# Graph message-passing layer with residual update and row normalisation

A Trainium2 kernel in raw Bass, and a series of changes to it. Each change is traced through the code, then its result is given.

The kernel updates nodes in groups of 2048 and destination-sorted edges in groups of 512; each engine runs five peeled groups and then a loop of four groups per trip. SP loads node rows and edge lists into four-slot rings, Pool gathers the edges' end rows and later scatters the updated rows, and first sorts the edges if they are unsorted. The tensor engine transposes rows into PSUM and multiplies them with weights split into high and low parts, while the scalar engine copies, applies ReLU and normalises some blocks. The vector engine makes low parts, adds residuals, takes statistics, sums messages with a scan and normalises the other blocks. Counting semaphores such as `turn_copied`, `low_made`, `z_done` and `edge_pre_done` order all engines by group number.

## The inputs

The reference program's inputs, by name, type and shape:

~~~text
x: float32 [100000, 128]
src: int32 [25000]
dst: int32 [25000]
L0_gnn_msg_w1: float32 [256, 128]
L0_gnn_msg_b1: float32 [128]
L0_gnn_msg_w2: float32 [128, 128]
L0_gnn_msg_b2: float32 [128]
L0_gnn_upd_w1: float32 [256, 128]
L0_gnn_upd_b1: float32 [128]
L0_gnn_upd_w2: float32 [128, 128]
L0_gnn_upd_b2: float32 [128]
~~~

## The kernel

This version passes the check below.

~~~python
from contextlib import ExitStack
import numpy as np
import concourse.bass as bass
from concourse import mybir
ALU = mybir.AluOpType
ACT = mybir.ActivationFunctionType
F32 = mybir.dt.float32
F32R = mybir.dt.float32r
BF16 = mybir.dt.bfloat16
I32 = mybir.dt.int32
P = 128
QUAD = 4
W = QUAD * P
ROWS = 16
NODES = P * ROWS
EDGES = W
NQ = ROWS // QUAD
RING = 4
PEEL = 5
EPS = 1e-5
TURNS = {0: 0, 1: 1, 2: 2, "src": 3, "dst": 4, 3: 5}
N_TURNS = len(TURNS)
LOWS = {0: 0, 1: 1, 2: 2, "src": 3, "dst": 4, 3: 5}
N_LOWS = len(LOWS)
OUTS = {0: 0, 1: 1, 2: 2, 3: 3, "edge": 4}
N_OUTS = len(OUTS)
BLOCKS = ROWS + QUAD
ACT_RUNS = [range(0, 3), range(3, 6), range(6, 10), range(10, 14)]
ACT_NORM = ACT_RUNS[-1].stop
DVE_RUNS = [range(14, 17), range(17, 19), range(19, 20)]
def gnn_resnorm(nc, x, src, dst, msg_w1, msg_b1, msg_w2, msg_b2, upd_w1, upd_b1, upd_w2, upd_b2, out):
    N, D = x.shape
    E = src.shape[0]
    GROUPS = -(-N // NODES)
    SHORT = GROUPS * NODES - N
    E_PAD = GROUPS * EDGES
    assert D == P and E_PAD >= E and (GROUPS - PEEL) % RING == 0 and SHORT % ROWS == 0
    LOOPS = (GROUPS - PEEL) // RING
    COLS = E_PAD // P
    PART = E_PAD // 16
    FIRST_CHECK = 2 * NODES - SHORT
    FAR = 1 << 20
    CHECKED = GROUPS - 2
    SPLIT = 10
    assert E % SPLIT == 0 and N < FAR
    src_pad = nc.dram_tensor("src_pad", [E_PAD], I32).ap()
    dst_pad = nc.dram_tensor("dst_pad", [E_PAD + 2], I32).ap()
    goes_on = nc.dram_tensor("goes_on", [E_PAD], BF16).ap()
    pairs = nc.dram_tensor("pairs", [E_PAD, 2], I32).ap()
    kept_rows = nc.dram_tensor("kept_rows", [GROUPS * P, QUAD * P], F32).ap()
    kept_index = nc.dram_tensor("kept_index", [GROUPS * P, QUAD], I32).ap()
    with ExitStack() as ctx:
        def sb(name, shape, dt=F32):
            return ctx.enter_context(nc.sbuf_tensor(name, shape, dt))
        def sem(name):
            return ctx.enter_context(nc.semaphore(name))
        def sems(name):
            return [sem(f"{name}{q}") for q in range(RING)]
        turned_ps = ctx.enter_context(nc.psum_tensor("turned_ps", [P, 2, W], F32))
        pre_ps = ctx.enter_context(nc.psum_tensor("pre_ps", [P, 2, W], F32))
        out_ps = ctx.enter_context(nc.psum_tensor("out_ps", [P, 2, W], F32))
        edge_ps = ctx.enter_context(nc.psum_tensor("edge_ps", [P, 2, W], F32))
        w_msg1, w_upd1 = sb("w_msg1", [P, 2, P]), sb("w_upd1", [P, 2, P])
        w_m = w_upd1[:, 1, :]
        HIGH, LOW = 0, 1
        msg1_parts, upd1_parts = (sb(n, [P, 2, 2, P], F32R) for n in ("msg1_parts", "upd1_parts"))
        src_parts, dst_parts, x_parts = (
            [t[:, part, half, :] for part in (HIGH, LOW)]
            for t, half in ((msg1_parts, 0), (msg1_parts, 1), (upd1_parts, 0)))
        w_msg2, w_msg2T, w_fold, w_out, ident = (
            sb(n, [P, P]) for n in ("w_msg2", "w_msg2T", "w_fold", "w_out", "ident"))
        b_h, b_msg2, b_fold, b_u, eps = (sb(n, [P, 1]) for n in ("b_h", "b_msg2", "b_fold", "b_u", "eps"))
        b_row = sb("b_row", [1, 3, P])
        b_split = sb("b_split", [1, 3, QUAD, P], BF16)
        b_parts = sb("b_parts", [3, W], BF16)
        ones = sb("ones", [3, P], BF16)
        zeros_i = sb("zeros_i", [1, P], I32)
        ends_i = sb("ends_i", [1, 2 * P], I32)
        node_x = sb("node_x", [P, RING, ROWS, P])
        node_z = sb("node_z", [P, RING, ROWS, P])
        src_i = sb("src_i", [P, RING, QUAD], I32)
        dst_i = sb("dst_i", [P, RING, QUAD + 1], I32)
        same = sb("same", [P, RING, W], BF16)
        src_x = sb("src_x", [P, RING, QUAD, P])
        dst_x = sb("dst_x", [P, RING, QUAD, P])
        edge_z = sb("edge_z", [P, RING, QUAD, P])
        out_i = sb("out_i", [P, RING, QUAD], I32)
        same_i = sb("same_i", [P, QUAD], I32)
        node_xT = sb("node_xT", [P, 2, 2, W], F32R)
        node_u = sb("node_u", [P, 2, W])
        src_xT = sb("src_xT", [P, 2, W], F32R)
        dst_xT = sb("dst_xT", [P, 2, W], F32R)
        edge_h = sb("edge_h", [P, W])
        edge_m = sb("edge_m", [P, W])
        summed = sb("summed", [P, 2, W])
        edge_pre = sb("edge_pre", [P, W])
        edge_u = sb("edge_u", [P, W])
        stats = sb("stats", [P, 2, BLOCKS, 3])
        std = sb("std", [P, BLOCKS])
        scale, shift = sb("scale", [P, 2, BLOCKS]), sb("shift", [P, 2, BLOCKS])
        all_dst, all_next, all_before = (sb(n, [P, COLS], I32) for n in ("all_dst", "all_next", "all_before"))
        all_same = sb("all_same", [P, COLS], BF16)
        ones_p = sb("ones_p", [P, 1])
        falls, falls_p = sb("falls", [P, COLS]), sb("falls_p", [P, 1])
        unsorted = sb("unsorted", [1, 1], I32)
        last_dst, checked_to, far = (sb(n, [1, GROUPS], I32) for n in ("last_dst", "checked_to", "far"))
        any_far = sb("any_far", [1, 1], I32)
        pair_in, pair_tile = sb("pair_in", [P, 2, COLS], I32), sb("pair_tile", [P, COLS, 2], I32)
        pair_col, place_col = sb("pair_col", [P, 2], I32), sb("place_col", [P, 1], I32)
        dst_f, number, places, less, equal_before = (
            sb(n, [P, COLS]) for n in ("dst_f", "number", "places", "less", "equal_before"))
        number_i, places_i = sb("number_i", [P, COLS], I32), sb("places_i", [P, COLS], I32)
        part_i, part_f = sb("part_i", [P, PART], I32), sb("part_f", [P, PART])
        part_number_i, part_number = sb("part_number_i", [P, PART], I32), sb("part_number", [P, PART])
        part_hits, part_before = sb("part_hits", [P, PART], BF16), sb("part_before", [P, PART], BF16)
        back_rows = sb("back_rows", [P, QUAD, P])
        back_i = sb("back_i", [P, QUAD], I32)
        weights_in = sem("weights_in")
        more_weights_in, before_in = sem("more_weights_in"), sem("before_in")
        waits_passed = sem("waits_passed")
        ident_made, pads_made, edges_ready = (sem(n) for n in ("ident_made", "pads_made", "edges_ready"))
        consts_made, split_made, rest_made, parts_in = (
            sem(n) for n in ("consts_made", "split_made", "rest_made", "parts_in"))
        set_pe, set_act = sem("set_pe"), sem("set_act")
        x_in, z_stored = sems("x_in"), sems("z_stored")
        src_i_in, dst_i_in, same_in = sems("src_i_in"), sems("dst_i_in"), sems("same_in")
        all_in, falls_made, falls_max, falls_added, unsorted_made = (
            sem(n) for n in ("all_in", "falls_made", "falls_max", "falls_added", "unsorted_made"))
        numbers_made, part_in, part_ready, compared, counted, places_made, placed = (
            sem(n) for n in ("numbers_made", "part_in", "part_ready", "compared", "counted", "places_made", "placed"))
        dst_f_made, number_moved, pair_loaded, col_made, apart, rewritten = (
            sem(n) for n in ("dst_f_made", "number_moved", "pair_loaded", "col_made", "apart", "rewritten"))
        in_order, all_same_made, goes_on_out = (sem(n) for n in ("in_order", "all_same_made", "goes_on_out"))
        checks_made, last_dst_in, far_made, any_far_made = (
            sem(n) for n in ("checks_made", "last_dst_in", "far_made", "any_far_made"))
        src_gathered, dst_gathered, scattered = sems("src_gathered"), sems("dst_gathered"), sems("scattered")
        turned, turn_copied = sem("turned"), sem("turn_copied")
        low_made, weights_high, weights_low = sem("low_made"), sem("weights_high"), sem("weights_low")
        pre_done, u_done = sem("pre_done"), sem("u_done")
        out_done, z_done, stats_done = sem("out_done"), sem("z_done"), sem("stats_done")
        h_pre, h_done, m_pre, m_done = (sem(n) for n in ("h_pre", "h_done", "m_pre", "m_done"))
        sum_done, edge_pre_ps, edge_pre_done, edge_u_done = (
            sem(n) for n in ("sum_done", "edge_pre_ps", "edge_pre_done", "edge_u_done"))
        same_i_done, out_i_done = sem("same_i_done"), sem("out_i_done")
        std_done, scale_done, shift_done = (sem(n) for n in ("std_done", "scale_done", "shift_done"))
        act_normed, dve_normed = sem("act_normed"), sem("dve_normed")
        back_in, back_out = sem("back_in"), sem("back_out")
        def first_node(g):
            return 0 if isinstance(g, int) and g == 0 else NODES * g - SHORT
        def use(i, r):
            return i + r // RING + 1
        def wait(eng, s, value):
            if not isinstance(value, int) or value > 0:
                eng.wait_ge(s, value)
        def wait_alone(eng, s, value):
            wait(eng, s, value)
            if not isinstance(value, int):
                eng.sem_inc(waits_passed, 1)
        def all_groups(eng, group):
            for r in range(PEEL):
                group(0, r)
            with eng.Fori(0, LOOPS) as i:
                for r in range(PEEL, PEEL + RING):
                    group(i, r)
        def block_of(q, b):
            return node_z[:, q, b, :] if b < ROWS else edge_z[:, q, b - ROWS, :]
        def whole(a):
            return a.rearrange("(p c) -> p c", p=P)
        def stores_of(q):
            return 16 * sum(1 for g in range(GROUPS) if g % RING == q) + 16 * (q == 0)
        block = ctx.enter_context(nc.Block())
        @block.sync
        def _(sp):
            def load_x(i, r):
                g, q = RING * i + r, r % RING
                wait(sp, z_done, N_OUTS * (g - RING) + OUTS[3] + 1)
                rows = x[bass.ds(first_node(g), NODES), :].rearrange("(p j) f -> p j f", j=ROWS)
                sp.dma_start(node_x[:, q], rows).then_inc(x_in[q], 16)
            def load_edges(i, r):
                load_ends(i, r)
                load_same(i, r)
            def load_ends(i, r):
                g, q = RING * i + r, r % RING
                if not isinstance(g, int) or g >= RING:
                    wait_alone(sp, src_gathered[q], 16 * QUAD * (use(i, r) - 1))
                    wait_alone(sp, dst_gathered[q], 16 * QUAD * (use(i, r) - 1))
                    sp.wait_ge(out_i_done, g - RING + 1)
                s = src_pad[bass.ds(EDGES * g, EDGES)].rearrange("(p j) -> p j", j=QUAD)
                sp.dma_start(src_i[:, q, :], s).then_inc(src_i_in[q], 16)
                d = dst_pad[bass.ds(EDGES * g + 1, EDGES)]
                d = bass.AP(d.tensor, d.offset, [[QUAD, P], [1, QUAD + 1]])
                sp.dma_start(dst_i[:, q, :], d).then_inc(dst_i_in[q], 16)
            def load_same(i, r):
                g, q = RING * i + r, r % RING
                wait_alone(sp, sum_done, g - RING + 1)
                row = goes_on[bass.ds(EDGES * g, EDGES)].rearrange("(a w) -> a w", a=1).partition_broadcast(P)
                sp.dma_start(same[:, q, :], row).then_inc(same_in[q], 16)
            def store(i, r):
                g, q = RING * i + r, r % RING
                sp.wait_ge(act_normed, g + 1)
                sp.wait_ge(dve_normed, g + 1)
                if isinstance(g, int) and g == 0:
                    full = (NODES - SHORT) // ROWS
                    for a, b in ((0, full // 8 * 8), (full // 8 * 8, full)):
                        rows = out[a * ROWS:b * ROWS, :].rearrange("(p j) f -> p j f", j=ROWS)
                        sp.dma_start(rows, node_z[a:b, q]).then_inc(z_stored[q], 16)
                    return
                rows = out[bass.ds(first_node(g), NODES), :].rearrange("(p j) f -> p j f", j=ROWS)
                sp.dma_start(rows, node_z[:, q]).then_inc(z_stored[q], 16)
            def lists(name):
                return name.rearrange("(a b) -> a b", a=SPLIT)
            sp.dma_start(lists(dst_pad[1:E + 1]), lists(dst)).then_inc(edges_ready, 16)
            sp.dma_start(lists(src_pad[0:E]), lists(src)).then_inc(edges_ready, 16)
            sp.wait_ge(pads_made, 3)
            n_pad = E_PAD - E
            sp.dma_start(dst_pad[0:1].rearrange("(a b) -> a b", a=1), ends_i[:, 0:1]).then_inc(edges_ready, 16)
            sp.dma_start(dst_pad[E + 1:].rearrange("(a b) -> a b", a=1), ends_i[:, P:P + n_pad + 1]).then_inc(edges_ready, 16)
            sp.dma_start(src_pad[E:E_PAD].rearrange("(a b) -> a b", a=1), zeros_i[:, 0:n_pad]).then_inc(edges_ready, 16)
            load_x(0, 0)
            halves = "(k p) f -> p k f"
            sp.dma_start(w_upd1[:, :, :], upd_w1.rearrange(halves, p=P)).then_inc(weights_in, 16)
            sp.wait_ge(edges_ready, 16 * 5)
            for tile, first in ((all_dst, 1), (all_next, 2)):
                sp.dma_start(tile[:, :], whole(dst_pad[first:first + E_PAD])).then_inc(all_in, 16)
            with nc.allow_non_contiguous_dma(reason="one bias in a partition"):
                sp.dma_start(b_u[:, :], upd_b1.rearrange("(p a) -> p a", a=1)).then_inc(weights_in, 16)
            sp.dma_start(b_row[:, 0, :], upd_b2.rearrange("(a f) -> a f", a=1)).then_inc(weights_in, 16)
            sp.dma_start(w_out[:, :], upd_w2).then_inc(weights_in, 16)
            sp.dma_start(w_msg1[:, :, :], msg_w1.rearrange(halves, p=P)).then_inc(more_weights_in, 16)
            sp.dma_start(w_msg2[:, :], msg_w2).then_inc(more_weights_in, 16)
            for tile, array in ((b_h, msg_b1), (b_msg2, msg_b2)):
                with nc.allow_non_contiguous_dma(reason="one bias in a partition"):
                    sp.dma_start(tile[:, :], array.rearrange("(p a) -> p a", a=1)).then_inc(more_weights_in, 16)
            sp.wait_ge(in_order, 1)
            load_ends(0, 0)
            sp.dma_start(all_before[:, :], whole(dst_pad[0:E_PAD])).then_inc(before_in, 16)
            sp.wait_ge(split_made, 3)
            for k in range(3):
                sp.dma_start(b_parts[k:k + 1, :], b_split[:, k, :, :].rearrange("a q f -> a (q f)")).then_inc(parts_in, 16)
            load_ends(0, 1)
            load_x(0, 1)
            sp.wait_ge(all_same_made, 1)
            sp.dma_start(whole(goes_on), all_same[:, :]).then_inc(goes_on_out, 16)
            with nc.allow_non_contiguous_dma(reason="one destination a group"):
                sp.dma_start(last_dst[:, :], dst_pad[1:E_PAD + 1].rearrange("(a g w) -> a g w", a=1, w=EDGES)[:, :, EDGES - 1]).then_inc(last_dst_in, 16)
            sp.wait_ge(goes_on_out, 16)
            load_same(0, 0)
            load_same(0, 1)
            for r in range(2, PEEL):
                sp.wait_ge(dst_gathered[r - 2], 16 * QUAD)
                load_x(0, r)
                load_edges(0, r)
            store(0, 0)
            with sp.Fori(0, LOOPS) as i:
                for r in range(PEEL, PEEL + RING):
                    load_x(i, r)
                    load_edges(i, r)
                    store(i, r - RING)
            for g in range(GROUPS - RING, GROUPS):
                store(0, g)
            for q in range(RING):
                sp.wait_ge(z_stored[q], stores_of(q))
        @block.tensor
        def _(pe):
            def turn(i, r, what):
                g, q = RING * i + r, r % RING
                order, bank = N_TURNS * g + TURNS[what], TURNS[what] % 2
                rows = {"src": src_x, "dst": dst_x}.get(what, node_x)
                first = 0 if what in ("src", "dst") else QUAD * what
                if what == "src":
                    pe.wait_ge(src_gathered[q], 16 * QUAD * use(i, r))
                elif what == "dst":
                    pe.wait_ge(dst_gathered[q], 16 * QUAD * use(i, r))
                elif what == 0:
                    pe.wait_ge(x_in[q], 16 * use(i, r))
                wait(pe, turn_copied, order - 1)
                before = next(w for w in TURNS if TURNS[w] == (TURNS[what] - 2) % N_TURNS)
                wait(pe, low_made, N_LOWS * (g - (TURNS[what] < 2)) + LOWS[before] + 1)
                for j in range(QUAD):
                    t = pe.transpose(turned_ps[:, bank, j * P:(j + 1) * P], rows[:, q, first + j, :], ident[:, :])
                t.then_inc(turned, 1)
            def product(to, weight, xT, start=True, stop=True, low_ready=lambda: None):
                pe.matmul(to, weight[LOW], xT[:, HIGH, :], start=start, stop=False)
                pe.matmul(to, weight[HIGH], xT[:, HIGH, :], start=False, stop=False)
                low_ready()
                return pe.matmul(to, weight[HIGH], xT[:, LOW, :], start=False, stop=stop)
            def node_pre(i, r, k):
                g = RING * i + r
                pe.wait_ge(turn_copied, N_TURNS * g + TURNS[k] + 1)
                wait(pe, u_done, NQ * g + k - 1)
                product(pre_ps[:, k % 2, :], x_parts, node_xT[:, k % 2],
                        low_ready=lambda: pe.wait_ge(low_made, N_LOWS * g + LOWS[k] + 1)).then_inc(pre_done, 1)
            def rows_out(i, r, what):
                g = RING * i + r
                order, bank = N_OUTS * g + OUTS[what], (r * N_OUTS + OUTS[what]) % 2
                wait(pe, z_done, order - 1)
                pe.matmul(out_ps[:, bank, :], ones[:, :], b_parts[:, :], start=True, stop=False, skip_group_check=True)
                if what == "edge":
                    pe.wait_ge(edge_u_done, g + 1)
                    u = edge_u
                else:
                    pe.wait_ge(u_done, NQ * g + what + 1)
                    u = node_u[:, what % 2, :]
                for j in range(QUAD):
                    y = pe.matmul(out_ps[:, bank, j * P:(j + 1) * P], u[:, j * P:(j + 1) * P], w_out[:, :],
                                  start=False, stop=(j == QUAD - 1), skip_group_check=True)
                y.then_inc(out_done, 1)
            def ends_pre(i, r):
                g = RING * i + r
                pe.wait_ge(turn_copied, N_TURNS * g + TURNS["dst"] + 1)
                wait(pe, edge_pre_done, g)
                product(edge_ps[:, 0, :], src_parts, src_xT, stop=False,
                        low_ready=lambda: pe.wait_ge(low_made, N_LOWS * g + LOWS["src"] + 1))
                product(edge_ps[:, 0, :], dst_parts, dst_xT, start=False,
                        low_ready=lambda: pe.wait_ge(low_made, N_LOWS * g + LOWS["dst"] + 1)).then_inc(h_pre, 1)
            def message(i, r):
                g = RING * i + r
                pe.wait_ge(h_done, g + 1)
                wait(pe, m_done, g)
                pe.matmul(edge_ps[:, 1, :], w_fold[:, :], edge_h[:, :], start=True, stop=True).then_inc(m_pre, 1)
            def destination_pre(i, r):
                product(edge_ps[:, 0, :], x_parts, dst_xT).then_inc(edge_pre_ps, 1)
            def group(i, r):
                before = (i, r - 1)
                turn(i, r, 0)
                if r:
                    rows_out(*before, 3)
                turn(i, r, 1)
                node_pre(i, r, 0)
                turn(i, r, 2)
                if r:
                    rows_out(*before, "edge")
                node_pre(i, r, 1)
                rows_out(i, r, 0)
                turn(i, r, "src")
                turn(i, r, "dst")
                node_pre(i, r, 2)
                rows_out(i, r, 1)
                ends_pre(i, r)
                turn(i, r, 3)
                rows_out(i, r, 2)
                message(i, r)
                node_pre(i, r, 3)
                destination_pre(i, r)
            pe.wait_ge(falls_max, 1)
            pe.wait_ge(numbers_made, 1)
            pe.matmul(out_ps[0:1, 1, 0:1], falls_p[:, :], ones_p[:, :], start=True, stop=True).then_inc(falls_added, 1)
            pe.wait_ge(ident_made, 2)
            pe.wait_ge(weights_in, 16 * 4)
            pe.wait_ge(more_weights_in, 16 * 4)
            pe.transpose(edge_ps[:, 0, 0:P], w_msg2[:, :], ident[:, :]).then_inc(set_pe, 1)
            pe.wait_ge(set_act, 1)
            pe.matmul(edge_ps[:, 1, 0:P], w_msg2T[:, :], w_m, start=True, stop=True)
            pe.matmul(edge_ps[:, 1, P:P + 1], w_m, b_msg2[:, :], start=True, stop=True).then_inc(set_pe, 1)
            pe.wait_ge(set_act, 3)
            pe.wait_ge(consts_made, 2)
            pe.wait_ge(unsorted_made, 1)
            pe.wait_ge(parts_in, 16 * 3)
            pe.wait_ge(weights_high, 2)
            pe.wait_ge(weights_low, 2)
            all_groups(pe, group)
            rows_out(0, GROUPS - 1, 3)
            rows_out(0, GROUPS - 1, "edge")
        @block.scalar
        def _(act):
            def copy_turned(i, r, what):
                g = RING * i + r
                order, bank = N_TURNS * g + TURNS[what], TURNS[what] % 2
                act.wait_ge(turned, order + 1)
                if what == "src":
                    wait(act, h_pre, g)
                    to = src_xT[:, HIGH, :]
                elif what == "dst":
                    wait(act, edge_pre_ps, g)
                    to = dst_xT[:, HIGH, :]
                else:
                    wait(act, pre_done, NQ * g + what - 1)
                    to = node_xT[:, what % 2, HIGH, :]
                act.activation(to, turned_ps[:, bank, :], ACT.Copy).then_inc(turn_copied, 1)
            def node_relu(i, r, k):
                g = RING * i + r
                act.wait_ge(pre_done, NQ * g + k + 1)
                wait(act, out_done, N_OUTS * g + OUTS[k - 2] + 1 if k >= 2 else N_OUTS * (g - 1) + OUTS[k + 2] + 1)
                act.activation(node_u[:, k % 2, :], pre_ps[:, k % 2, :], ACT.Relu, bias=b_u[:, :]).then_inc(u_done, 1)
            def edge_relu(i, r):
                g = RING * i + r
                act.wait_ge(edge_pre_done, g + 1)
                wait(act, out_done, N_OUTS * (g - 1) + OUTS["edge"] + 1)
                act.activation(edge_u[:, :], edge_pre[:, :], ACT.Relu, bias=b_u[:, :]).then_inc(edge_u_done, 1)
            def deviation(i, r):
                g = RING * i + r
                act.wait_ge(stats_done, N_OUTS * (g + 1))
                wait(act, scale_done, g)
                act.activation(std[:, :], stats[:, r % 2, :, 2], ACT.Sqrt, bias=eps[:, :], scale=1.0 / P).then_inc(std_done, 1)
            def normalise(i, r, blocks, last=False):
                g, q = RING * i + r, r % RING
                act.wait_ge(shift_done, g + 1)
                for b in blocks:
                    z = block_of(q, b)
                    n = act.activation(z, z, ACT.Identity, bias=shift[:, r % 2, b:b + 1], scale=scale[:, r % 2, b:b + 1])
                if last:
                    n.then_inc(act_normed, 1)
            def ends_relu(i, r):
                g = RING * i + r
                act.wait_ge(h_pre, g + 1)
                wait(act, m_pre, g)
                act.activation(edge_h[:, :].rearrange("f (p j) -> f j p", j=QUAD),
                               edge_ps[:, 0, :].rearrange("f (j p) -> f j p", j=QUAD), ACT.Relu,
                               bias=b_h[:, :]).then_inc(h_done, 1)
            def message_bias(i, r):
                g = RING * i + r
                act.wait_ge(m_pre, g + 1)
                wait(act, sum_done, g)
                act.activation(edge_m[:, :], edge_ps[:, 1, :], ACT.Identity, bias=b_fold[:, :]).then_inc(m_done, 1)
            def group(i, r):
                before, twice_before = (i, r - 1), (i, r - 2)
                copy_turned(i, r, 0)
                copy_turned(i, r, 1)
                if r:
                    edge_relu(*before)
                node_relu(i, r, 0)
                copy_turned(i, r, 2)
                if r > 1:
                    normalise(*twice_before, ACT_RUNS[2])
                node_relu(i, r, 1)
                if r:
                    deviation(*before)
                copy_turned(i, r, "src")
                copy_turned(i, r, "dst")
                if r > 1:
                    normalise(*twice_before, ACT_RUNS[3], last=True)
                node_relu(i, r, 2)
                if r:
                    normalise(*before, ACT_RUNS[0])
                ends_relu(i, r)
                copy_turned(i, r, 3)
                if r:
                    normalise(*before, ACT_RUNS[1])
                message_bias(i, r)
                node_relu(i, r, 3)
            act.wait_ge(weights_in, 16 * 4)
            act.activation(upd1_parts[:, HIGH], w_upd1[:, :, :], ACT.Copy).then_inc(weights_high, 1)
            act.wait_ge(more_weights_in, 16 * 4)
            act.activation(msg1_parts[:, HIGH], w_msg1[:, :, :], ACT.Copy).then_inc(weights_high, 1)
            act.wait_ge(set_pe, 1)
            act.activation(w_msg2T[:, :], edge_ps[:, 0, 0:P], ACT.Copy).then_inc(set_act, 1)
            act.wait_ge(set_pe, 2)
            act.activation(w_fold[:, :], edge_ps[:, 1, 0:P], ACT.Copy).then_inc(set_act, 1)
            act.activation(b_fold[:, :], edge_ps[:, 1, P:P + 1], ACT.Copy).then_inc(set_act, 1)
            act.wait_ge(set_act, 3)
            act.wait_ge(consts_made, 2)
            all_groups(act, group)
            edge_relu(0, GROUPS - 1)
            for run in ACT_RUNS[2:]:
                normalise(0, GROUPS - 2, run, last=run is ACT_RUNS[-1])
            deviation(0, GROUPS - 1)
            normalise(0, GROUPS - 1, range(0, ACT_NORM), last=True)
        @block.vector
        def _(dve):
            def low_part(i, r, what):
                g = RING * i + r
                bank = TURNS[what] % 2
                to = {"src": src_xT, "dst": dst_xT}[what] if what in ("src", "dst") else node_xT[:, what % 2]
                dve.wait_ge(turn_copied, N_TURNS * g + TURNS[what] + 1)
                dve.tensor_tensor(to[:, LOW, :], turned_ps[:, bank, :], to[:, HIGH, :], ALU.subtract).then_inc(low_made, 1)
            def residual(i, r, what, between=lambda: None):
                g, q = RING * i + r, r % RING
                order, bank = N_OUTS * g + OUTS[what], (r * N_OUTS + OUTS[what]) % 2
                if what == "edge":
                    if not isinstance(g, int) or g >= RING:
                        dve.wait_ge(scattered[q], 16 * QUAD * (use(i, r) - 1))
                    z, rows, b0 = edge_z[:, q], dst_x[:, q], ROWS
                else:
                    if what == 0 and (not isinstance(g, int) or g >= RING):
                        dve.wait_ge(z_stored[q], 16 * (use(i, r) - 1) + 16 * (q == 0))
                    b0 = QUAD * what
                    z, rows = node_z[:, q, b0:b0 + QUAD, :], node_x[:, q, b0:b0 + QUAD, :]
                dve.wait_ge(out_done, order + 1)
                dve.tensor_tensor(z, out_ps[:, bank, :].rearrange("p (j f) -> p j f", j=QUAD), rows, ALU.add).then_inc(z_done, 1)
                between()
                dve.wait_ge(z_done, order + 1)
                for j in range(0, QUAD, 2):
                    s = dve.bn_stats(stats[:, r % 2, b0 + j:b0 + j + 2, :].rearrange("p b s -> p (b s)"),
                                     z[:, j:j + 2, :].rearrange("p b f -> p f b"))
                s.then_inc(stats_done, 1)
            def inverse_deviation(i, r):
                g = RING * i + r
                dve.wait_ge(std_done, g + 1)
                wait(dve, act_normed, g - 1)
                dve.reciprocal(scale[:, r % 2, :], std[:, :]).then_inc(scale_done, 1)
            def shifts(i, r):
                g = RING * i + r
                dve.wait_ge(scale_done, g + 1)
                dve.scalar_tensor_tensor(shift[:, r % 2, :], stats[:, r % 2, :, 1], -1.0, scale[:, r % 2, :], ALU.mult, ALU.mult).then_inc(shift_done, 1)
            def normalise(i, r, blocks, last=False):
                g, q = RING * i + r, r % RING
                dve.wait_ge(shift_done, g + 1)
                for b in blocks:
                    z = block_of(q, b)
                    n = dve.tensor_scalar(z, z, scale[:, r % 2, b:b + 1], shift[:, r % 2, b:b + 1], ALU.mult, ALU.add)
                if last:
                    n.then_inc(dve_normed, 1)
            def same_as_next(i, r):
                g, q = RING * i + r, r % RING
                dve.wait_ge(dst_i_in[q], 16 * use(i, r))
                dve.tensor_tensor(same_i[:, :], dst_i[:, q, 0:QUAD], dst_i[:, q, 1:], ALU.is_equal).then_inc(same_i_done, 1)
            def scatter_index(i, r):
                g, q = RING * i + r, r % RING
                dve.wait_ge(same_i_done, g + 1)
                dve.scalar_tensor_tensor(out_i[:, q, :], same_i[:, :], float(FAR), dst_i[:, q, 0:QUAD],
                                         ALU.mult, ALU.add).then_inc(out_i_done, 1)
            def sum_edges(i, r):
                g = RING * i + r
                dve.wait_ge(m_done, g + 1)
                dve.wait_ge(same_in[r % RING], 16 * use(i, r))
                first = isinstance(g, int) and g == 0
                wait(dve, sum_done, g)
                dve.tensor_tensor_scan(summed[:, r % 2, :], same[:, r % RING, :], edge_m[:, :],
                                       0.0 if first else summed[:, (r - 1) % 2, W - 1:W],
                                       ALU.mult, ALU.add).then_inc(sum_done, 1)
            def edge_update(i, r):
                g = RING * i + r
                dve.wait_ge(edge_pre_ps, g + 1)
                dve.wait_ge(sum_done, g + 1)
                wait(dve, edge_u_done, g)
                dve.tensor_tensor(edge_pre[:, :].rearrange("f (j p) -> f j p", j=QUAD),
                                  edge_ps[:, 0, :].rearrange("f (j p) -> f j p", j=QUAD),
                                  summed[:, r % 2, :].rearrange("f (p j) -> f j p", j=QUAD),
                                  ALU.add).then_inc(edge_pre_done, 1)
            def group(i, r):
                before = (i, r - 1)
                low_part(i, r, 0)
                if r:
                    edge_update(*before)
                    residual(*before, 3)
                low_part(i, r, 1)
                if r:
                    residual(*before, "edge", lambda: same_as_next(*before))
                    scatter_index(*before)
                low_part(i, r, 2)
                residual(i, r, 0)
                low_part(i, r, "src")
                if r:
                    inverse_deviation(*before)
                    shifts(*before)
                low_part(i, r, "dst")
                residual(i, r, 1, lambda: normalise(*before, DVE_RUNS[0]) if r else None)
                low_part(i, r, 3)
                residual(i, r, 2, lambda: normalise(*before, DVE_RUNS[1]) if r else None)
                sum_edges(i, r)
                if r:
                    normalise(*before, DVE_RUNS[2], last=True)
            def order_edges():
                dve.memset(ones_p[:, :], 1.0).then_inc(numbers_made, 1)
                dve.wait_ge(all_in, 16 * 2)
                dve.tensor_tensor(falls[:, :], all_dst[:, :], all_next[:, :], ALU.is_gt).then_inc(falls_made, 1)
                dve.wait_ge(falls_made, 1)
                dve.tensor_reduce(falls_p[:, :], falls[:, :], mybir.AxisListType.X, ALU.max).then_inc(falls_max, 1)
                dve.wait_ge(falls_added, 1)
                dve.tensor_copy(unsorted[:, :], out_ps[0:1, 1, 0:1]).then_inc(unsorted_made, 1)
                dve.wait_ge(unsorted_made, 1)
                with dve.If(dve.value_load(unsorted[:, :]) > 0):
                    count_places()
                with dve.Else():
                    dve.sem_inc(waits_passed, 1)
            def mark_sums():
                dve.wait_ge(in_order, 1)
                dve.wait_ge(before_in, 16)
                dve.tensor_tensor(all_same[:, :], all_dst[:, :], all_before[:, :], ALU.is_equal).then_inc(all_same_made, 1)
            def mark_far():
                dve.wait_ge(last_dst_in, 16)
                dve.wait_ge(checks_made, 1)
                dve.tensor_tensor(far[:, :], last_dst[:, :], checked_to[:, :], ALU.is_ge).then_inc(far_made, 1)
                dve.wait_ge(far_made, 1)
                dve.tensor_reduce(any_far[:, :], far[:, 0:CHECKED], mybir.AxisListType.X, ALU.max).then_inc(any_far_made, 1)
            def count_places():
                dve.wait_ge(checks_made, 3)
                dve.tensor_copy(dst_f[:, :], all_dst[:, :]).then_inc(dst_f_made, 1)
                dve.tensor_copy(number[:, :], number_i[:, :]).then_inc(dst_f_made, 1)
                dve.tensor_copy(part_number[:, :], part_number_i[:, :]).then_inc(dst_f_made, 1)
                dve.memset(places[:, :], 0.0).then_inc(dst_f_made, 1)
                dve.wait_ge(dst_f_made, 4)
                with dve.Fori(0, E_PAD // PART) as part:
                    dve.wait_ge(part_in, 16 * part + 16)
                    dve.tensor_copy(part_f[:, :], part_i[:, :]).then_inc(part_ready, 1)
                    wait_alone(dve, part_ready, part + 1)
                    with dve.Fori(0, COLS) as c:
                        edge, at = dst_f[:, bass.ds(c, 1)], number[:, bass.ds(c, 1)]
                        dve.tensor_scalar(part_hits[:, :], part_f[:, :], edge, None, ALU.is_lt, ALU.add,
                                          accum_out=less[:, bass.ds(c, 1)]).then_inc(compared, 1)
                        dve.tensor_scalar(part_before[:, :], part_number[:, :], at, None, ALU.is_lt).then_inc(compared, 1)
                        dve.wait_ge(compared, part * (3 * COLS) + 3 * c + 2)
                        dve.scalar_tensor_tensor(part_hits[:, :], part_f[:, :], edge, part_before[:, :], ALU.is_equal,
                                                 ALU.mult, accum_out=equal_before[:, bass.ds(c, 1)]).then_inc(compared, 1)
                        dve.wait_ge(compared, part * (3 * COLS) + 3 * c + 3)
                    dve.tensor_tensor(places[:, :], places[:, :], less[:, :], ALU.add).then_inc(counted, 1)
                    dve.wait_ge(counted, part * 3 + 1)
                    dve.tensor_tensor(places[:, :], places[:, :], equal_before[:, :], ALU.add).then_inc(counted, 1)
                    dve.tensor_scalar(number[:, :], number[:, :], float(-PART), None, ALU.add).then_inc(counted, 1)
                    dve.wait_ge(counted, part * 3 + 3)
                dve.tensor_copy(places_i[:, :], places[:, :]).then_inc(placed, 1)
            dve.memset(ones[:, :], 1.0).then_inc(consts_made, 1)
            dve.memset(eps[:, :], EPS).then_inc(consts_made, 1)
            order_edges()
            for whole_w, parts, loaded in ((w_upd1, upd1_parts, weights_in), (w_msg1, msg1_parts, more_weights_in)):
                dve.wait_ge(loaded, 16 * 4)
                dve.wait_ge(weights_high, 1 if parts is upd1_parts else 2)
                dve.tensor_tensor(parts[:, LOW], whole_w[:, :, :], parts[:, HIGH], ALU.subtract).then_inc(weights_low, 1)
            dve.wait_ge(weights_in, 16 * 4)
            for k in range(3):
                part = b_row[:, k:k + 1, :]
                if k:
                    dve.wait_ge(rest_made, k)
                for j in range(QUAD):
                    c = dve.tensor_copy(b_split[:, k, j:j + 1, :], part)
                c.then_inc(split_made, 1)
                if k < 2:
                    dve.wait_ge(split_made, k + 1)
                    dve.tensor_tensor(b_row[:, k + 1:k + 2, :], part, b_split[:, k, 0:1, :], ALU.subtract).then_inc(rest_made, 1)
            mark_sums()
            mark_far()
            all_groups(dve, group)
            last = (0, GROUPS - 1)
            edge_update(*last)
            residual(*last, 3)
            residual(*last, "edge", lambda: same_as_next(*last))
            scatter_index(*last)
            inverse_deviation(*last)
            shifts(*last)
            normalise(*last, range(ACT_NORM, BLOCKS), last=True)
        @block.gpsimd
        def _(pool):
            def gather(i, r):
                g, q = RING * i + r, r % RING
                pool.wait_ge(src_i_in[q], 16 * use(i, r))
                wait_alone(pool, turned, N_TURNS * (g - RING) + TURNS["src"] + 1)
                for j in range(QUAD):
                    pool.indirect_dma_start(src_x[:, q, j, :], None, x[:, :],
                                            bass.IndirectOffsetOnAxis(ap=src_i[:, q, j:j + 1], axis=0),
                                            bounds_check=N - 1, oob_is_err=False).then_inc(src_gathered[q], 16)
                pool.wait_ge(dst_i_in[q], 16 * use(i, r))
                wait_alone(pool, z_done, N_OUTS * (g - RING) + OUTS["edge"] + 1)
                for j in range(QUAD):
                    pool.indirect_dma_start(dst_x[:, q, j, :], None, x[:, :],
                                            bass.IndirectOffsetOnAxis(ap=dst_i[:, q, j:j + 1], axis=0),
                                            bounds_check=N - 1, oob_is_err=False).then_inc(dst_gathered[q], 16)
            def scatter(q, rows, index, done):
                for j in range(QUAD):
                    pool.indirect_dma_start(out[:, :], bass.IndirectOffsetOnAxis(ap=index[:, j:j + 1], axis=0),
                                            rows[:, j, :], None,
                                            bounds_check=N - 1, oob_is_err=False).then_inc(done, 16)
            def edge_rows_made(g):
                wait_alone(pool, act_normed, g + 1)
                wait_alone(pool, dve_normed, g + 1)
                wait_alone(pool, out_i_done, g + 1)
            def nodes_stored(i, r):
                q = r % RING
                wait_alone(pool, z_stored[q], 16 * use(i, r) + 16 * (q == 0))
            def near(g):
                return pool.value_load(far[:, bass.ds(g, 1)]) < 1
            def scatter_if_stored(i, r):
                g, q = RING * i + r, r % RING
                edge_rows_made(g)
                nodes_stored(i, r + 1)
                with pool.If(near(g)):
                    scatter(q, edge_z[:, q], out_i[:, q], scattered[q])
                with pool.Else():
                    rows = kept_rows[bass.ds(P * g, P), :].rearrange("p (j f) -> p j f", j=QUAD)
                    pool.dma_start(rows, edge_z[:, q]).then_inc(scattered[q], 16 * (QUAD - 1))
                    pool.dma_start(kept_index[bass.ds(P * g, P), :], out_i[:, q]).then_inc(scattered[q], 16)
            def group(i, r):
                gather(i, r)
                scatter_if_stored(i, r - PEEL)
            def place_edges():
                pool.iota(number_i[:, :], [[1, COLS]], base=0, channel_multiplier=COLS).then_inc(checks_made, 1)
                pool.iota(part_number_i[:, :], [[1, PART]], base=0, channel_multiplier=0).then_inc(checks_made, 1)
                with pool.Fori(0, E_PAD // PART) as part:
                    row = dst_pad[bass.ds(PART * part + 1, PART)].rearrange("(a w) -> a w", a=1).partition_broadcast(P)
                    pool.dma_start(part_i[:, :], row).then_inc(part_in, 16)
                    wait_alone(pool, part_ready, part + 1)
                pool.dma_start(pair_in[:, 0, :], whole(src_pad)).then_inc(pair_loaded, 16)
                pool.dma_start(pair_in[:, 1, :], whole(dst_pad[1:E_PAD + 1])).then_inc(pair_loaded, 16)
                pool.wait_ge(pair_loaded, 32)
                pool.wait_ge(placed, 1)
                with pool.Fori(0, COLS) as c:
                    pool.tensor_copy(pair_col[:, :], pair_in[:, :, bass.ds(c, 1)].rearrange("p k a -> p (k a)")).then_inc(col_made, 1)
                    pool.tensor_copy(place_col[:, :], places_i[:, bass.ds(c, 1)]).then_inc(col_made, 1)
                    wait_alone(pool, col_made, 2 * c + 2)
                    pool.indirect_dma_start(pairs[:, :], bass.IndirectOffsetOnAxis(ap=place_col[:, :], axis=0),
                                            pair_col[:, :], None, bounds_check=E_PAD - 1, oob_is_err=False).then_inc(rewritten, 16)
                    wait_alone(pool, rewritten, 16 * c + 16)
                done = 16 * COLS
                pool.dma_start(pair_tile[:, :, :], pairs.rearrange("(p c) k -> p c k", p=P)).then_inc(rewritten, 16)
                pool.wait_ge(rewritten, done + 16)
                pool.tensor_copy(pair_in[:, 0, :], pair_tile[:, :, 0]).then_inc(apart, 1)
                pool.tensor_copy(pair_in[:, 1, :], pair_tile[:, :, 1]).then_inc(apart, 1)
                pool.wait_ge(apart, 2)
                pool.dma_start(whole(src_pad), pair_in[:, 0, :]).then_inc(rewritten, 16)
                pool.dma_start(whole(dst_pad[1:E_PAD + 1]), pair_in[:, 1, :]).then_inc(rewritten, 16)
                pool.wait_ge(rewritten, done + 48)
                pool.dma_start(all_dst[:, :], whole(dst_pad[1:E_PAD + 1])).then_inc(rewritten, 16)
                pool.wait_ge(rewritten, done + 64)
            pool.memset(zeros_i[:, :], 0).then_inc(pads_made, 1)
            pool.memset(ends_i[:, 0:P], -1).then_inc(pads_made, 1)
            pool.memset(ends_i[:, P:], N).then_inc(pads_made, 1)
            pool.memset(ident[:, :], 0.0).then_inc(ident_made, 1)
            pool.wait_ge(ident_made, 1)
            pool.affine_select(ident[:, :], ident[:, :], [[-1, P]], ALU.not_equal, 1.0, base=0,
                               channel_multiplier=1).then_inc(ident_made, 1)
            pool.iota(checked_to[:, :], [[NODES, GROUPS]], base=FIRST_CHECK, channel_multiplier=0).then_inc(checks_made, 1)
            pool.wait_ge(unsorted_made, 1)
            with pool.If(pool.value_load(unsorted[:, :]) > 0):
                place_edges()
                pool.sem_inc(in_order, 1)
            with pool.Else():
                pool.sem_inc(in_order, 1)
            for r in range(PEEL):
                gather(0, r)
            pool.wait_ge(any_far_made, 1)
            with pool.Fori(0, LOOPS) as i:
                for r in range(PEEL, PEEL + RING):
                    group(i, r)
            for g in range(GROUPS - PEEL, CHECKED):
                scatter_if_stored(0, g)
            nodes_stored(0, GROUPS - 1)
            for g in range(CHECKED, GROUPS):
                edge_rows_made(g)
                scatter(g % RING, edge_z[:, g % RING], out_i[:, g % RING], scattered[g % RING])
            for q in range(RING):
                pool.wait_ge(scattered[q], 16 * QUAD * sum(1 for g in range(GROUPS) if g % RING == q))
            pool.wait_ge(any_far_made, 1)
            with pool.If(pool.value_load(any_far[:, :]) > 0):
                with pool.Fori(0, CHECKED) as g:
                    with pool.If(near(g)):
                        idle = src_pad[0:EDGES].rearrange("(p j) -> p j", j=QUAD)
                        pool.dma_start(back_i[:, :], idle).then_inc(back_in, 32)
                        wait_alone(pool, back_in, 32 * g + 32)
                        pool.dma_start(back_i[:, :], idle).then_inc(back_out, 16 * QUAD)
                    with pool.Else():
                        rows = kept_rows[bass.ds(P * g, P), :].rearrange("p (j f) -> p j f", j=QUAD)
                        pool.dma_start(back_rows[:, :, :], rows).then_inc(back_in, 16)
                        pool.dma_start(back_i[:, :], kept_index[bass.ds(P * g, P), :]).then_inc(back_in, 16)
                        wait_alone(pool, back_in, 32 * g + 32)
                        scatter(0, back_rows, back_i, back_out)
                    wait_alone(pool, back_out, 16 * QUAD * g + 16 * QUAD)
            with pool.Else():
                pool.sem_inc(waits_passed, 1)
_INS = ["x", "src", "dst", "L0_gnn_msg_w1", "L0_gnn_msg_b1", "L0_gnn_msg_w2", "L0_gnn_msg_b2",
        "L0_gnn_upd_w1", "L0_gnn_upd_b1", "L0_gnn_upd_w2", "L0_gnn_upd_b2"]
def kernel(**inputs):
    import concourse.bacc as bacc
    from concourse.bass_utils import run_bass_kernel_spmd
    nc = bacc.Bacc("TRN2", target_bir_lowering=False, num_devices=1)
    arrays, args = {}, []
    for name in _INS:
        a = np.ascontiguousarray(inputs[name])
        arrays[f"in_{name}"] = a
        args.append(nc.dram_tensor(f"in_{name}", a.shape, mybir.dt.from_np(a.dtype), kind="ExternalInput").ap())
    shape = inputs["x"].shape
    args.append(nc.dram_tensor("out_0", shape, F32, kind="ExternalOutput").ap())
    gnn_resnorm(nc, *args)
    r = run_bass_kernel_spmd(nc, [arrays], core_ids=[0])
    return r.results[0]["out_0"]
~~~

## The check

Each version is built for the chip and then run in the instruction-level simulator with its race detector on. The run must end, and the outputs must be finite and agree with the reference within bounds. A version can fail by a data race (a PSUM bank conflict among them), a semaphore race, a deadlock, NaN or inf, wrong values, a read of memory that it has not written, or a refusal by the build. The simulator fills memory that was never written with NaN and refuses most reads of bytes that still belong to an earlier tile.

## Change 1, to the kernel above

~~~diff
--- before.py
+++ after.py
@@ -550,6 +550,7 @@
                 sum_edges(i, r)
                 if r:
                     normalise(*before, DVE_RUNS[2], last=True)
+                edge_update(i, r)
             def order_edges():
                 dve.memset(ones_p[:, :], 1.0).then_inc(numbers_made, 1)
                 dve.wait_ge(all_in, 16 * 2)
~~~

The change adds a call of edge_update(i, r) at the end of the vector engine's group, and leaves the calls of edge_update(*before) and edge_update(*last) where they are. Two things are to be checked: whether each edge_pre_done count that ends_pre waits for comes after the last read of that group's edge_ps[:, 0, :], and whether edge_pre is never written while edge_relu may read it.

Each `edge_update` raises `edge_pre_done` once, and group 0 now gets two calls, one ending its own group and `edge_update(*before)` in group 1. In group 1 `ends_pre` waits for count 1, which the first read of `edge_ps[:, 0, :]` raises. It also waits for `turn_copied` 11, a copy issued after `deviation(0, 0)`, which needs `stats_done` 5; the vector engine's strict FIFO puts that `bn_stats` behind the second read. The bank is safe, though not through the count.

Between the two calls stands only `low_part(i, r, 0)`, which waits for `turn_copied` 7, a copy ahead of `edge_relu`. The call itself waits for `edge_pre_ps` 1 and `sum_done` 1; `wait(dve, edge_u_done, g)` with g = 0 emits nothing. `sum_done` 1 comes from `sum_edges`, ahead of the first call, and the vector engine never waits for `edge_pre_done`. The Trainium skill's VectorE page says the pipeline flush is no data-visibility fence, so the two writes of `edge_pre` are unordered, a data race. `edge_relu`, freed by count 1, is unordered against the second write too, but the write pair conflicts whichever side that read falls.

Verdict: it fails with a data race.

Result: the version failed with a data race.

~~~text
RaceCondition: Single-core race (core 0)
WRITE(edge_pre) without proper synchronization with prior op WRITE(edge_pre) which is DVE instruction #42, but this WRITE is only synchronized with DVE instructions through #41.
Prior Instruction I-2439 : DVE TensorTensor wait:S[sum_done]>=1 out=[dt.float32@edge_pre_set:[[512, 128], [1, 512]]] in=[dt.float32@edge_ps_set:[[1024, 128], [1, 512]], dt.float32@summed_set:[[1024, 128], [1, 4], [4, 128]]] op=AluOpType.add  update:S[edge_pre_done]++1
Current Instruction I-2444 : DVE TensorTensor wait:S[sum_done]>=1 out=[dt.float32@edge_pre_set:[[512, 128], [1, 512]]] in=[dt.float32@edge_ps_set:[[1024, 128], [1, 512]], dt.float32@summed_set:[[1024, 128], [1, 4], [4, 128]]] op=AluOpType.add  update:S[edge_pre_done]++1
~~~

## Change 2, to the kernel above

~~~diff
--- before.py
+++ after.py
@@ -542,6 +542,7 @@
                 low_part(i, r, "src")
                 if r:
                     inverse_deviation(*before)
+                    scatter_index(*before)
                     shifts(*before)
                 low_part(i, r, "dst")
                 residual(i, r, 1, lambda: normalise(*before, DVE_RUNS[0]) if r else None)
~~~

The change adds a call of scatter_index(*before) between inverse_deviation(*before) and shifts(*before) in the vector engine's group, and keeps the call after the edge residual. Two things are to be checked: whether every write of out_i for a group is finished before scatter reads it, and whether each out_i_done count that load_ends and edge_rows_made wait for stands for the group they mean.

In group 1 the vector engine now writes `out_i` for group 0 twice, after the edge residual and again after `inverse_deviation(*before)`. `scatter` reads it behind `edge_rows_made(0)`, which waits for `dve_normed` 1. `normalise(*before, DVE_RUNS[2], last=True)` raises that, and the vector engine's strict FIFO holds it behind both calls, so both writes precede the read.

`out_i_done` now rises by two for every group but the last. In `edge_rows_made` the wait for `dve_normed` covers this. `load_ends(0, 4)` refills `dst_i[:, 0, :]`, since 4 % RING is 0, once the group 0 gathers reach 64 and `out_i_done` reaches 4 - 4 + 1 = 1. The first `scatter_index` of group 0 raises that count; `load_x(0, 4)` before it asks only for `z_done` 4, raised earlier still.

The second call must yet read `dst_i[:, q, 0:QUAD]`, behind `low_part(i, r, 2)`, `residual(i, r, 0)` and `low_part(i, r, "src")`, and it waits only for `same_i_done` 1. The refill and this read are unordered, a data race; a refill that lands first gives group 0's rows the destinations of group 4.

Verdict: it fails with a data race.

Result: the version failed with a data race.

~~~text
RaceCondition: Single-core race (core 0)
READ(dst_i) without proper synchronization with prior op WRITE(dst_i) that updates dst_i_in0 to 32, but this READ only waited on dst_i_in0 >= 16. The prior op is SDMA packets on HWDGE queue of SP (qSPDynamicHW) engines 0,1,2,3,4,5,6,7,8,9,10,11,12,13,14,15 (#39 on engine 0).
Prior Instruction I-104 :  SP DMACopy out=[dt.int32@dst_i_set:[[20, 128], [1, 5]]] in=[dt.int32@dst_pad_set+2049:[[4, 128], [1, 5]]] queue=qSPDynamicHW mode=Copy oob_is_err=True cce_op=AluOpType.bypass single_packet=False ant_dge_precooked=True  update:S[dst_i_in0]+=16
[cut]
~~~

## Change 3, to the kernel above

~~~diff
--- before.py
+++ after.py
@@ -427,17 +427,17 @@
                     deviation(*before)
                 copy_turned(i, r, "src")
                 copy_turned(i, r, "dst")
+                node_relu(i, r, 2)
                 if r > 1:
                     normalise(*twice_before, ACT_RUNS[3], last=True)
-                node_relu(i, r, 2)
-                if r:
-                    normalise(*before, ACT_RUNS[0])
                 ends_relu(i, r)
                 copy_turned(i, r, 3)
                 if r:
-                    normalise(*before, ACT_RUNS[1])
+                    normalise(*before, ACT_RUNS[0])
                 message_bias(i, r)
                 node_relu(i, r, 3)
+                if r:
+                    normalise(*before, ACT_RUNS[1])
             act.wait_ge(weights_in, 16 * 4)
             act.activation(upd1_parts[:, HIGH], w_upd1[:, :, :], ACT.Copy).then_inc(weights_high, 1)
             act.wait_ge(more_weights_in, 16 * 4)
@@ -531,17 +531,16 @@
                 before = (i, r - 1)
                 low_part(i, r, 0)
                 if r:
-                    edge_update(*before)
-                    residual(*before, 3)
-                low_part(i, r, 1)
-                if r:
-                    residual(*before, "edge", lambda: same_as_next(*before))
+                    residual(*before, 3, lambda: low_part(i, r, 1))
+                    residual(*before, "edge", lambda: low_part(i, r, 2))
+                else:
+                    low_part(i, r, 1)
+                    low_part(i, r, 2)
+                residual(i, r, 0, lambda: same_as_next(*before) if r else None)
+                low_part(i, r, "src")
+                if r:
+                    inverse_deviation(*before)
                     scatter_index(*before)
-                low_part(i, r, 2)
-                residual(i, r, 0)
-                low_part(i, r, "src")
-                if r:
-                    inverse_deviation(*before)
                     shifts(*before)
                 low_part(i, r, "dst")
                 residual(i, r, 1, lambda: normalise(*before, DVE_RUNS[0]) if r else None)
@@ -550,6 +549,7 @@
                 sum_edges(i, r)
                 if r:
                     normalise(*before, DVE_RUNS[2], last=True)
+                edge_update(i, r)
             def order_edges():
                 dve.memset(ones_p[:, :], 1.0).then_inc(numbers_made, 1)
                 dve.wait_ge(all_in, 16 * 2)
@@ -621,7 +621,6 @@
             mark_far()
             all_groups(dve, group)
             last = (0, GROUPS - 1)
-            edge_update(*last)
             residual(*last, 3)
             residual(*last, "edge", lambda: same_as_next(*last))
             scatter_index(*last)
~~~

The change moves edge_update to the end of its own group, places low_part and same_as_next calls inside residual calls, moves scatter_index later, and delays several ACT normalise runs. Two things are to be checked: whether the new orders on the vector and scalar engines leave no cycle of waits, and whether edge_update runs exactly once for every group, the last included, before edge_relu reads edge_pre.

In group g `edge_update(i, r)` waits for `edge_pre_ps` g + 1. The tensor engine gets there through `message`, fed by `ends_relu`, and `node_pre(i, r, 3)`, which needs `low_made` 6g + 6 from `low_part(i, r, 3)`, higher in that vector group. `residual(*before, 3)` needs `rows_out(*before, 3)`, issued before turn 1; `residual(*before, "edge")` needs turn 2, `node_pre(i, r, 0)` and `edge_relu(*before)`, which ask for no more than `low_made` 6g + 1 and `edge_pre_done` g. So neither needs the `low_part` inside it. `ACT_RUNS[3]` needs `shift_done` g - 1, from the previous vector group. `ACT_RUNS[0]` needs g, from `shifts(*before)`, whose `deviation(*before)` and source copy stand higher on the scalar engine. Every wait points at earlier work, so no circle closes.

The loops give PEEL + RING * LOOPS = GROUPS groups, each ending in one `edge_update`, the last included. `edge_relu` of group g waits for `edge_pre_done` g + 1, that group's own increment, and the next write of `edge_pre` waits for `edge_u_done` g + 1. Each value is written once and read before it is replaced.

Verdict: it passes the check.

Result: the version passed the check.

## Change 4, on top of change 3

~~~diff
--- before.py
+++ after.py
@@ -427,9 +427,11 @@
                     deviation(*before)
                 copy_turned(i, r, "src")
                 copy_turned(i, r, "dst")
-                node_relu(i, r, 2)
                 if r > 1:
                     normalise(*twice_before, ACT_RUNS[3], last=True)
+                node_relu(i, r, 2)
+                if r:
+                    normalise(*before, ACT_RUNS[0])
                 ends_relu(i, r)
                 copy_turned(i, r, 3)
                 if r:
~~~

The change moves node_relu(i, r, 2) below normalise(*twice_before, ACT_RUNS[3], last=True) on the scalar engine and adds a call of normalise(*before, ACT_RUNS[0]) after it, ahead of ends_relu. Two things are to be checked: whether the scalar engine's wait on shift_done before node_relu and ends_relu can always be met, and whether each node_z block in ACT_RUNS[0] is scaled and shifted exactly once per group.

In group g `normalise(*twice_before, ACT_RUNS[3], last=True)` waits for `shift_done` g - 1, raised in the previous vector group. The added call waits for g, raised by `shifts(*before)`. On the vector engine that stands behind `residual(i, r, 0)`, `low_part(i, r, "src")` and `inverse_deviation(*before)`, which need `node_relu(i, r, 0)`, the source copy and `deviation(*before)`, all higher on the scalar engine. Both waits are met.

`ACT_RUNS[0]` holds blocks 0, 1 and 2. The version it starts from already normalises them after `copy_turned(i, r, 3)`, so `act.activation(z, z, ACT.Identity` now runs twice on each. In group 1 the second pass reads block 0 of group 0, which the first pass wrote without raising a semaphore. Between them the scalar engine waits for `h_pre` 2, `m_pre` 1, `turned` 12, `pre_done` 6 and again `shift_done` 1; the newest scalar work these prove is `turn_copied` 11, the destination copy ahead of the first pass.

The Trainium skill's VectorE page treats a same-engine read after write as needing a semaphore, so the read of `node_z` is a data race. Scaling twice also spoils the values, but outputs are compared only after the run.

Verdict: it fails with a data race.

Result: the version failed with a data race.

~~~text
RaceCondition: Single-core race (core 0)
READ(node_z) without proper synchronization with prior op WRITE(node_z) which is Activation instruction #28, but this READ is only synchronized with Activation instructions through #26.
Prior Instruction I-1639 : ACT Activation wait:S[shift_done]>=1 out=[dt.float32@node_z_set:[[8192, 128], [1, 128]]] in=[dt.float32@node_z_set:[[8192, 128], [1, 128]], dt.float32@shift_set:[[40, 128], [1, 1]], dt.float32@scale_set:[[40, 128], [1, 1]], 0] func=ActivationFunctionType.Identity 
Current Instruction I-1649 : ACT Activation wait:S[shift_done]>=1 out=[dt.float32@node_z_set:[[8192, 128], [1, 128]]] in=[dt.float32@node_z_set:[[8192, 128], [1, 128]], dt.float32@shift_set:[[40, 128], [1, 1]], dt.float32@scale_set:[[40, 128], [1, 1]], 0] func=ActivationFunctionType.Identity 
~~~

## Change 5, to the kernel above

~~~diff
--- before.py
+++ after.py
@@ -427,11 +427,9 @@
                     deviation(*before)
                 copy_turned(i, r, "src")
                 copy_turned(i, r, "dst")
+                node_relu(i, r, 2)
                 if r > 1:
                     normalise(*twice_before, ACT_RUNS[3], last=True)
-                node_relu(i, r, 2)
-                if r:
-                    normalise(*before, ACT_RUNS[0])
                 ends_relu(i, r)
                 copy_turned(i, r, 3)
                 if r:
~~~

The change moves node_relu(i, r, 2) above normalise(*twice_before, ACT_RUNS[3], last=True) on the scalar engine and removes the call of normalise(*before, ACT_RUNS[0]) that preceded ends_relu. Two things are to be checked: whether every node_z block of a group is normalised exactly once before act_normed counts that group, and whether node_relu's waits on pre_done and out_done can be met ahead of that act_normed increment.

`ACT_RUNS` splits blocks 0 to 13 into 0-2, 3-5, 6-9 and 10-13, and `DVE_RUNS` takes 14 to 19. The scalar engine's group now calls `normalise` with `ACT_RUNS[1]` for `*before` and with `ACT_RUNS[2]` and `ACT_RUNS[3]` for `*twice_before`. After the loop, `ACT_RUNS[2:]` serves group GROUPS - 2, and `range(0, ACT_NORM)` serves group GROUPS - 1 alone. So blocks 0, 1 and 2 of every earlier group are never normalised. `act_normed` is still raised behind block 13, so `store` goes ahead and writes 3 of the 16 rows in each partition as `residual` left them, with no mean subtracted and no division by the deviation.

`node_relu(i, r, 2)` waits for `pre_done` 4g + 3 and `out_done` 5g + 1. `node_pre(i, r, 2)` and `rows_out(i, r, 0)` need `turn_copied` 6g + 3, `low_made` 6g + 3, `u_done` 4g + 1 and `z_done` 5g - 1. None needs the `act_normed` increment now behind it; `inverse_deviation(*before)` asks for g - 2, raised one scalar group earlier. The run ends with finite outputs, and the unnormalised rows are wrong values.

Verdict: it gives wrong values.

Result: the version gave wrong values.

~~~text
output 0 (100000, 128): relative error 4.198e-02 (under 2e-2 is asked for); farthest at (78881, 73): 3.5448391437530518 for 2.6626100540161133
~~~
